# DiT transformer block: adaptive layer norm, 16-head attention, gated GELU MLP

A Trainium2 kernel in Tile, and a series of changes to it. Each change is traced through the code, then its result is given.

A front part computes the modulation vectors, folds the gates into copies of the output weights in DRAM, and projects queries, keys and values for batch 0. The main loop then walks 128 units (batch, query block, head) in four groups each: TensorE makes scores into `ps_s`, ScalarE copies them to one of eight `e` tiles, VectorE subtracts the maximum, ScalarE takes the exponential, and TensorE weighs the values. Between these, `fill` spends a running `credit` on generator steps: batch 1's projections first, then projection and MLP of each finished block, with TensorE output in two `ps_f` banks. A step's matmuls are issued inside `fill`, while its evacuation is a closure in `dones`, called near the end of the iteration. `seq` keeps every engine in program order, and semaphores follow from tracked tile accesses.

## The inputs

The reference program's inputs, by name, type and shape:

~~~text
x: float32 [2, 2048, 576]
cond_1152: float32 [2, 576]
L0_cond_W_qkv: float32 [576, 1728]
L0_cond_b_qkv: float32 [1728]
L0_cond_W_proj: float32 [576, 576]
L0_cond_b_proj: float32 [576]
L0_cond_W_fc1: float32 [576, 2304]
L0_cond_b_fc1: float32 [2304]
L0_cond_W_fc2: float32 [2304, 576]
L0_cond_b_fc2: float32 [576]
L0_cond_W_ada: float32 [576, 3456]
L0_cond_b_ada: float32 [3456]
~~~

## The kernel

This version passes the check below.

~~~python
import math
from contextlib import ExitStack
import concourse.bass as bass
import concourse.tile as tile
from concourse import mybir
from concourse.bass import ds, ts
from concourse.masks import make_identity
from concourse._compat import with_exitstack
F32 = mybir.dt.float32
AF = mybir.ActivationFunctionType
ALU = mybir.AluOpType
AX = mybir.AxisListType
PSUM = bass.MemoryType.PSUM
DRAM = bass.MemoryType.DRAM
P = 128
EPS = 1e-06
@with_exitstack
def dit_block_kernel(
    ctx: ExitStack,
    tc: tile.TileContext,
    x: bass.AP,
    cond: bass.AP,
    w_qkv: bass.AP,
    b_qkv: bass.AP,
    w_proj: bass.AP,
    b_proj: bass.AP,
    w_fc1: bass.AP,
    b_fc1: bass.AP,
    w_fc2: bass.AP,
    b_fc2: bass.AP,
    w_ada: bass.AP,
    b_ada: bass.AP,
    out: bass.AP,
):
    nc = tc.nc
    B, L, C = x.shape
    H = 16
    D = C // H
    FF = w_fc1.shape[1]
    SCALE = D ** (-0.5)
    KC = (C + P - 1) // P
    KL = C - (KC - 1) * P
    CP = KC * P
    QB = 512
    NQB = L // QB
    TB = QB // P
    HA = D + 1
    NF = FF // P
    C2 = C // 2
    HALF = L // 2
    NG = HALF // (2 * P)
    def seq(ins):
        return tc.keep_in_program_order(ins)
    def rows(kc):
        return P if kc < KC - 1 else KL + 1
    def pieces(w):
        return w[0 : (KC - 1) * P].rearrange("(kc p) n -> p kc n", p=P), w[(KC - 1) * P : C]
    const = ctx.enter_context(tc.tile_pool(name="const", bufs=1))
    scratch = ctx.enter_context(tc.tile_pool(name="scratch", bufs=1, space=DRAM))
    qk_d = [scratch.tile([2 * C, L], F32, name=f"qk_d{b}") for b in range(B)]
    v_d = [scratch.tile([L, H * HA], F32, name=f"v_d{b}") for b in range(B)]
    wpr_d = [scratch.tile([C + 1, C], F32, name=f"wpr_d{b}") for b in range(B)]
    w2_d = [scratch.tile([FF, C], F32, name=f"w2_d{b}") for b in range(B)]
    gb_d = [scratch.tile([C], F32, name=f"gb_d{b}") for b in range(B)]
    NB = B * NQB
    o_d = [scratch.tile([C, QB], F32, name=f"o_d{k}") for k in range(NB)]
    sum_d = [scratch.tile([H, QB], F32, name=f"sum_d{k}") for k in range(NB)]
    rec_d = [scratch.tile([H, QB], F32, name=f"rec_d{k}") for k in range(NB)]
    m_d = [scratch.tile([P, TB], F32, name=f"m_d{u}") for u in range(NB * H)]
    ident = const.tile([P, P], F32, name="ident")
    make_identity(nc, ident)
    qscale = const.tile([P, 1], F32, name="qscale")
    nc.vector.memset(qscale, 1.0)
    nc.vector.memset(qscale[0:64, :], SCALE)
    mod = const.tile([P, 4, KC, B], F32, name="mod")
    nc.vector.memset(mod, 0.0)
    nc.vector.memset(mod[KL : KL + 1, :, KC - 1, :], 1.0)
    def stats_of(pool, src, mv, name):
        st = pool.tile([P, 2, nc.vector.BN_STATS_DIM], F32, tag="st", name=f"st_{name}", bufs=4)
        for n in range(2):
            seq(nc.vector.bn_stats(out=st[:, n, :], in_=src[:, ts(n, C2)]))
        seq(nc.vector.bn_aggr(out=mv, in_=st))
    def rstd_of(pool, mvs, name):
        n = mvs.shape[1]
        rs = pool.tile([P, TB], F32, tag="rs", name=f"rs_{name}", bufs=2)
        y = rs[:, :n]
        v = pool.tile([P, TB], F32, tag="va", name=f"va_{name}", bufs=2)[:, :n]
        t = pool.tile([P, TB], F32, tag="te", name=f"te_{name}", bufs=2)[:, :n]
        whole = lambda a: a.bitcast(mybir.dt.int32)
        seq(nc.vector.tensor_scalar_add(v, mvs[:, :, 1], EPS))
        seq(nc.vector.tensor_single_scalar(whole(t), whole(v), 1, op=ALU.arith_shift_right))
        seq(
            nc.vector.tensor_scalar(
                whole(y), whole(t), -1.0, float(0x5F3759DF), op0=ALU.mult, op1=ALU.add
            )
        )
        for _ in range(3):
            seq(nc.vector.tensor_mul(t, y, y))
            seq(nc.vector.scalar_tensor_tensor(t, t, -0.5, v, op0=ALU.mult, op1=ALU.mult))
            seq(nc.vector.scalar_tensor_tensor(y, t, 1.5, y, op0=ALU.add, op1=ALU.mult))
        nm = pool.tile([P, TB], F32, tag="nm", name=f"nm_{name}", bufs=2)
        seq(
            nc.vector.scalar_tensor_tensor(
                nm[:, :n], mvs[:, :, 0], -1.0, rs[:, :n], op0=ALU.mult, op1=ALU.mult
            )
        )
        return rs, nm
    def modulated(dst, pt, norm, kc, b, on_act):
        sc, sh = (mod[:, 2 * norm + i, kc, b : b + 1] for i in range(2))
        if on_act:
            seq(nc.scalar.activation(dst, pt, AF.Identity, bias=sh, scale=sc))
        else:
            seq(nc.vector.tensor_scalar(dst, pt, sc, sh, op0=ALU.mult, op1=ALU.add))
    with ExitStack() as front:
        enter = front.enter_context
        ps_w = enter(tc.tile_pool(name="ps_w", bufs=3, space=PSUM))
        ps_b = enter(tc.tile_pool(name="ps_b", bufs=2, space=PSUM))
        def wide(name):
            return ps_w.tile([P, 2, 512], F32, tag="w", name=name)
        def bank(name):
            return ps_b.tile([P, 512], F32, tag="b", name=name)
        evp = enter(tc.tile_pool(name="ev", bufs=4))
        wq_p = enter(tc.tile_pool(name="wqkv", bufs=1))
        hp = enter(tc.tile_pool(name="h", bufs=2))
        lnp = enter(tc.tile_pool(name="ln", bufs=4))
        ap = enter(tc.tile_pool(name="ada", bufs=1))
        awp = enter(tc.tile_pool(name="ada_w", bufs=2))
        wgp = enter(tc.tile_pool(name="wg", bufs=3))
        c_in = ap.tile([B, CP], F32, name="c_in")
        nc.vector.memset(c_in, 0.0)
        nc.vector.memset(c_in[:, C : C + 1], 1.0)
        c_raw = ap.tile([B, C], F32, name="c_raw")
        seq(nc.sync.dma_start(out=c_raw, in_=cond))
        def load_ada(part):
            cols = ts(part, C)
            wa = awp.tile([P, KC, C], F32, tag="wa", name=f"wa_{part}")
            main, last = pieces(w_ada)
            seq(nc.sync.dma_start(out=wa[:, 0 : KC - 1, :], in_=main[:, :, cols]))
            seq(nc.sync.dma_start(out=wa[0:KL, KC - 1, :], in_=last[:, cols]))
            seq(nc.sync.dma_start(out=wa[KL : KL + 1, KC - 1, :], in_=b_ada[cols].unsqueeze(0)))
            return wa
        def queries_keys_values(b, tb):
            mvs = lnp.tile([P, TB, nc.vector.BN_AGGR_DIM], F32, tag="mv", name=f"mv_{b}_{tb}", bufs=2)
            xts, xns = [], []
            for i in range(TB):
                xt = lnp.tile([P, C], F32, tag="xt", name=f"xt_{b}_{tb}_{i}", bufs=8)
                seq(nc.scalar.dma_start(out=xt, in_=x[b, ts(tb * TB + i, P), :]))
                xts.append(xt)
            yield
            for i in range(TB):
                stats_of(lnp, xts[i], mvs[:, i, :], f"{b}_{tb}_{i}")
            rs, nm = rstd_of(lnp, mvs, f"{b}_{tb}")
            for i in range(TB):
                xn = lnp.tile([P, CP], F32, tag="xn", name=f"xn_{b}_{tb}_{i}", bufs=6)
                seq(nc.vector.memset(xn[:, C:CP], 0.0))
                seq(
                    nc.vector.tensor_scalar(
                        xn[:, 0:C], xts[i], rs[:, i : i + 1], nm[:, i : i + 1],
                        op0=ALU.mult, op1=ALU.add,
                    )
                )
                xns.append(xn)
            yield
            hT = hp.tile([P, KC, QB], F32, tag="hT", name=f"hT_{b}_{tb}")
            for kc in range(KC):
                pt = bank(f"pt_{b}_{tb}_{kc}")
                for i in range(TB):
                    seq(nc.tensor.transpose(pt[:, ts(i, P)], xns[i][:, ts(kc, P)], ident))
                modulated(hT[:, kc, :], pt, 0, kc, b, kc % 2 == 1)
            yield
            for m in range(2 * C // P):
                pq = bank(f"pq_{b}_{tb}_{m}")
                for kc in range(KC):
                    seq(
                        nc.tensor.matmul(
                            pq,
                            lhsT=w_in[: rows(kc), kc, ts(m, P)],
                            rhs=hT[: rows(kc), kc, :],
                            start=(kc == 0),
                            stop=(kc == KC - 1),
                        )
                    )
                ev = evp.tile([P, QB], F32, tag="ev", name=f"ev_{b}_{tb}_{m}")
                if m < C // P:
                    seq(nc.scalar.mul(ev, pq, SCALE))
                elif m == C // P:
                    seq(nc.vector.tensor_scalar_mul(ev, pq, qscale))
                else:
                    seq(nc.vector.tensor_copy(ev, pq))
                seq(nc.sync.dma_start(out=qk_d[b][ts(m, P), ts(tb, QB)], in_=ev))
                yield
            for i in range(TB):
                t = tb * TB + i
                pv = wide(f"pv_{b}_{t}")
                for n in range(2):
                    for kc in range(KC):
                        seq(
                            nc.tensor.matmul(
                                pv[:, n, :C2],
                                lhsT=hT[: rows(kc), kc, ts(i, P)],
                                rhs=w_in[: rows(kc), kc, ds(2 * C + n * C2, C2)],
                                start=(kc == 0),
                                stop=(kc == KC - 1),
                            )
                        )
                vt = evp.tile([P, H, HA], F32, tag="vt", name=f"vt_{b}_{t}", bufs=3)
                seq(nc.vector.memset(vt[:, :, 0:1], 1.0))
                to = vt.rearrange("p (n h) e -> p n h e", n=2)
                for n in range(2):
                    src = pv[:, n, :C2].rearrange("p (h d) -> p h d", d=D)
                    if i % 2:
                        seq(nc.scalar.copy(to[:, n, :, 1:HA], src))
                    else:
                        seq(nc.vector.tensor_copy(to[:, n, :, 1:HA], src))
                seq(nc.sync.dma_start(out=v_d[b][ts(t, P), :], in_=vt.rearrange("p h e -> p (h e)")))
                yield
        stages = [queries_keys_values(0, tb) for tb in range(NQB)]
        next(stages[0])
        was = {0: load_ada(0), 1: load_ada(1)}
        w_in = wq_p.tile([P, KC, 3 * C], F32, name="w_in")
        main, last = pieces(w_qkv)
        for n in range(3):
            cols = ts(n, C)
            to = w_in[:, :, cols]
            by = nc.sync if n else nc.gpsimd
            seq(by.dma_start(out=to[:, 0 : KC - 1, :], in_=main[:, :, cols]))
            seq(by.dma_start(out=to[0:KL, KC - 1, :], in_=last[:, cols]))
            seq(by.dma_start(out=to[KL : KL + 1, KC - 1, :], in_=b_qkv[cols].unsqueeze(0)))
        next(stages[1])
        seq(nc.scalar.activation(c_in[:, 0:C], c_raw, AF.Silu))
        pt = bank("pt_c")
        for kc in range(KC):
            seq(nc.tensor.transpose(pt[:, ts(kc, B)], c_in[:, ts(kc, P)], ident[:B, :B]))
        cT = ap.tile([P, KC, B], F32, name="cT")
        seq(nc.vector.tensor_copy(cT.rearrange("p k b -> p (k b)"), pt[:, 0 : KC * B]))
        c_bc = ap.tile([P, B, KC, P], F32, name="c_bc")
        for b in range(B):
            for kc in range(KC):
                seq(
                    nc.vector.tensor_copy(
                        c_bc[:, b, kc, :], cT[:, kc, b : b + 1].to_broadcast([P, P])
                    )
                )
        def modulation(part):
            wa = was.pop(part)
            pa = bank(f"pa_{part}")
            for fc in range(KC):
                m = P if fc < KC - 1 else KL
                for kc in range(KC):
                    seq(
                        nc.tensor.matmul(
                            pa[:m, ts(fc, B)],
                            lhsT=wa[: rows(kc), kc, ds(fc * P, m)],
                            rhs=cT[: rows(kc), kc, :],
                            start=(kc == 0),
                            stop=(kc == KC - 1),
                        )
                    )
            to = 2 * (part // 3) + (1 - part % 3)
            add = 1.0 if part % 3 == 1 else 0.0
            for m, lo, hi in ((P, 0, KC - 1), (KL, KC - 1, KC)):
                seq(
                    nc.vector.tensor_scalar_add(
                        mod[:m, to, lo:hi, :].rearrange("p k b -> p (k b)"),
                        pa[:m, lo * B : hi * B],
                        add,
                    )
                )
        def gates(part, made):
            wa = was.pop(part)
            for b in range(B):
                pg = wide(f"pg_{part}_{b}")
                for n in range(2):
                    for kc in range(KC):
                        seq(
                            nc.tensor.matmul(
                                pg[:, n, :C2],
                                lhsT=c_bc[: rows(kc), b, kc, :],
                                rhs=wa[: rows(kc), kc, ts(n, C2)],
                                start=(kc == 0),
                                stop=(kc == KC - 1),
                            )
                        )
                g = ap.tile([P, C], F32, name=f"gate_{part}_{b}")
                seq(
                    nc.vector.tensor_copy(
                        g.rearrange("p (i n) -> p i n", i=2), pg[:, :, :C2]
                    )
                )
                made.append(g)
                yield
        def gated(jobs):
            ws = []
            def load(i):
                src, rows_, n = jobs[i][:3]
                w = wgp.tile([P, 3, C], F32, tag="wg_in", name=f"wgi_{i}")
                seq(nc.gpsimd.dma_start(out=w[:rows_, :n, :], in_=src))
                ws.append(w)
            load(0)
            load(1)
            yield
            yield
            for i, (_, rows_, n, gs, dsts) in enumerate(jobs):
                if i + 2 < len(jobs):
                    load(i + 2)
                for b in range(B):
                    wg = wgp.tile([P, 3, C], F32, tag="wg", name=f"wg_{i}_{b}")
                    seq(
                        nc.vector.tensor_mul(
                            wg[:rows_, :n, :],
                            ws[i][:rows_, :n, :],
                            gs[b][:rows_, :].unsqueeze(1).to_broadcast([rows_, n, C]),
                        )
                    )
                    seq(nc.gpsimd.dma_start(out=dsts[b], in_=wg[:rows_, :n, :]))
                    yield
        def later():
            was[2] = load_ada(2)
            was[5] = load_ada(5)
            yield
            yield
            yield
            yield
            g1 = []
            yield from gates(2, g1)
            was[3] = load_ada(3)
            g2 = []
            yield from gates(5, g2)
            was[4] = load_ada(4)
            half = [ap.tile([P, C], F32, name=f"half_{b}") for b in range(B)]
            for b in range(B):
                seq(nc.vector.tensor_scalar_mul(half[b], g2[b], 0.5))
                r = ap.tile([1, C], F32, name=f"b2_{b}")
                seq(nc.gpsimd.dma_start(out=r, in_=b_fc2.unsqueeze(0)))
                seq(nc.vector.tensor_mul(r, r, g2[b][0:1, :]))
                seq(nc.gpsimd.dma_start(out=gb_d[b].unsqueeze(0), in_=r))
            yield
            split = lambda w: [
                (pieces(w)[0][:, kc : kc + 2, :], P, 2) for kc in range(0, KC - 1, 2)
            ] + [(w[(KC - 1) * P : C].unsqueeze(1), KL, 1)]
            to = [split(wpr_d[b]) for b in range(B)]
            jobs = [
                (*job, g1, [to[b][i][0] for b in range(B)])
                for i, job in enumerate(split(w_proj))
            ]
            jobs.append(
                (
                    b_proj.unsqueeze(0).unsqueeze(1), 1, 1, g1,
                    [wpr_d[b][C : C + 1].unsqueeze(1) for b in range(B)],
                )
            )
            src = w_fc2.rearrange("(f p) n -> p f n", p=P)
            dsts = [w2_d[b].rearrange("(f p) n -> p f n", p=P) for b in range(B)]
            for f in range(0, NF, 3):
                at = slice(f, f + 3)
                jobs.append((src[:, at, :], P, 3, half, [d[:, at, :] for d in dsts]))
            yield from gated(jobs)
            modulation(3)
            yield
            modulation(4)
        next(stages[0])
        modulation(0)
        modulation(1)
        rest = later()
        next(rest)
        next(stages[0])
        for n, stage in enumerate(stages):
            if n + 2 < NQB:
                next(stages[n + 2])
            if n + 1 < NQB:
                next(stages[n + 1])
            for i, _ in enumerate(stage):
                next(rest, None)
                if i == 6 and n + 1 < NQB:
                    next(stages[n + 1])
        for _ in rest:
            pass
    NU = NB * H
    with ExitStack() as main_part:
        pool = lambda name, bufs, **kw: main_part.enter_context(
            tc.tile_pool(name=name, bufs=bufs, **kw)
        )
        ps_s = pool("ps_s", 2, space=PSUM)
        ps_f = pool("ps_f", 2, space=PSUM)
        ps_v = pool("ps_v", 1, space=PSUM)
        ep = pool("e", 8)
        kp = pool("k", 2)
        np_ = pool("n", 2)
        bp = pool("blk", 2)
        mp = pool("mlp", 2)
        xp = pool("xn", 4)
        class Unit:
            def __init__(self, u):
                self.u = u
                self.blk, self.h = divmod(u, H)
                self.b, self.qb = divmod(self.blk, NQB)
                self.es = {}
            def load_keys(self):
                u, b, h = self.u, self.b, self.h
                self.kT = kp.tile([P, HALF], F32, tag="kT", name=f"kT_{u}")
                self.qT = kp.tile([P, QB], F32, tag="qT", name=f"qT_{u}")
                for i in range(2):
                    at = ds(64 * i, D)
                    seq(
                        nc.sync.dma_start(
                            out=self.kT[at, :], in_=qk_d[b][ds(C + h * D, D), ts(i, HALF)]
                        )
                    )
                    seq(
                        nc.sync.dma_start(
                            out=self.qT[at, :], in_=qk_d[b][ds(h * D, D), ts(self.qb, QB)]
                        )
                    )
            def load_values(self):
                self.v = kp.tile([P, L // P * HA + 64 - HA], F32, tag="v", name=f"v_{self.u}")
                nt = L // P * HA
                seq(nc.vector.memset(self.v[:, nt:], 0.0))
                seq(
                    nc.sync.dma_start(
                        out=self.v[:, :nt].rearrange("p (t e) -> p t e", e=HA),
                        in_=v_d[self.b].rearrange("(t p) e -> p t e", p=P)[
                            :, :, ds(self.h * HA, HA)
                        ],
                    )
                )
            def scores(self, g):
                e = ep.tile([P, 2, 2, QB], F32, tag="e", name=f"e_{self.u}_{g}")
                self.es[g] = e
                tiles = []
                for j in range(2):
                    s = ps_s.tile([P, 2, 512], F32, tag="s", name=f"s_{self.u}_{g}_{j}")
                    for i in range(2):
                        at = ds(64 * i, D)
                        for c in range(2):
                            seq(
                                nc.tensor.matmul(
                                    s[ts(c, 64), i, :],
                                    lhsT=self.kT[at, ds((2 * g + j) * P + 64 * c, 64)],
                                    rhs=self.qT[at, :],
                                    start=True,
                                    stop=True,
                                )
                            )
                    tiles.append(s)
                return tiles
            def keep(self, g, tiles):
                for j, s in enumerate(tiles):
                    seq(nc.scalar.copy(self.es[g][:, j], s))
            def maxima(self, g):
                one, two = (self.es[g][:, j].rearrange("p i n -> p (i n)") for j in range(2))
                top = lambda out, x, y: seq(nc.vector.tensor_max(out, x, y))
                if g == 0:
                    self.acc = np_.tile([P, 2 * QB], F32, tag="acc", name=f"acc_{self.u}", bufs=1)
                    top(self.acc, one, two)
                    return
                a = self.acc
                top(a, a, one)
                top(a, a, two)
                if g == NG - 1:
                    self.am = a[:, :QB]
                    top(self.am, a[:, :QB], a[:, QB:])
            def turn(self):
                self.pt = bank(f"mt_{self.u}").rearrange("p (i n) -> p i n", i=TB)
                for i in range(TB):
                    seq(
                        nc.tensor.transpose(
                            self.pt[:, i, :],
                            self.am.rearrange("p (n i) -> p i n", i=TB)[:, i, :],
                            ident,
                        )
                    )
            def across(self):
                mx = np_.tile([P, TB], F32, tag="mx", name=f"mx_{self.u}")
                seq(nc.vector.tensor_reduce(out=mx, in_=self.pt, op=ALU.max, axis=AX.X))
                seq(nc.sync.dma_start(out=m_d[self.u], in_=mx))
                self.m = np_.tile([P, QB], F32, tag="m", name=f"m_{self.u}")
                flat = m_d[self.u].rearrange("p i -> (p i)")
                seq(nc.sync.dma_start(out=self.m, in_=flat.partition_broadcast(P)))
            def less(self, g):
                e = self.es[g].rearrange("p j i n -> p (j i) n")
                m = self.m.unsqueeze(1).to_broadcast([P, 4, QB])
                seq(nc.vector.tensor_sub(e, e, m))
            def exps(self, g):
                e = self.es[g].rearrange("p j i n -> p (j i n)")
                seq(nc.scalar.activation(e, e, AF.Exp))
            def weigh(self, g):
                if g == 0:
                    self.av = ps_v.tile([P, 2, 512], F32, tag="av", name=f"av_{self.u}")
                e = self.es.pop(g)
                for j in range(2):
                    for r in range(2):
                        for i in range(2):
                            c = 2 * g + j
                            seq(
                                nc.tensor.matmul(
                                    self.av[ts(i, 64), r, :],
                                    lhsT=self.v[ts(r, 64), ds((c + i * (HALF // P)) * HA, 64)],
                                    rhs=e[ts(r, 64), j, i, :],
                                    start=(c == 0),
                                    stop=(c == HALF // P - 1),
                                )
                            )
            def take(self):
                self.up = np_.tile([P, QB], F32, tag="up", name=f"up_{self.u}", bufs=1)
                seq(nc.scalar.copy(self.up, self.av[:, 0, :]))
                seq(nc.vector.tensor_add(self.up, self.up, self.av[:, 1, :]))
            def store(self):
                o = np_.tile([P, QB], F32, tag="o", name=f"o_{self.u}", bufs=1)
                seq(nc.scalar.copy(o[:HA, :], self.up[64 : 64 + HA, :]))
                seq(nc.vector.tensor_add(o[:HA, :], o[:HA, :], self.up[:HA, :]))
                seq(nc.sync.dma_start(out=o_d[self.blk][ts(self.h, D), :], in_=o[1:HA, :]))
                seq(nc.sync.dma_start(out=sum_d[self.blk][ds(self.h, 1), :], in_=o[0:1, :]))
        NT3 = 3
        state = {"wpr": None, "turn": 0}
        flat_rows = lambda t: t.rearrange("h (a x) -> (h a) x", x=H * QB // P)
        def bank(name):
            return ps_f.tile([P, 512], F32, tag="f", name=name)
        def room(name, n=2):
            if not state["busy"]:
                state["turn"] += 1
                if state["turn"] % 3:
                    t = ps_s.tile([P, 2, 512], F32, tag="s", name=name)
                    return [t[:, i, :] for i in range(2)]
            return [bank(f"{name}_{i}") for i in range(n)]
        def load_cols(key, w, bias, lo, n):
            t = mp.tile([P, KC, 2 * P], F32, tag="w1", name=f"w1_{key}_{lo}")
            main, last = pieces(w)
            cols = ds(lo, n)
            seq(nc.gpsimd.dma_start(out=t[:, 0 : KC - 1, :n], in_=main[:, :, cols]))
            seq(nc.gpsimd.dma_start(out=t[0:KL, KC - 1, :n], in_=last[:, cols]))
            seq(
                nc.gpsimd.dma_start(out=t[KL : KL + 1, KC - 1, :n], in_=bias[cols].unsqueeze(0))
            )
            return t
        def load_square(key, src):
            if state["wpr"] is None or state["wpr"][0] != key:
                t = bp.tile([P, KC, C], F32, tag="wpr", name=f"wpr_{key}", bufs=1)
                rest, bias = src
                main = rest[0 : (KC - 1) * P].rearrange("(kc p) n -> p kc n", p=P)
                seq(nc.gpsimd.dma_start(out=t[:, 0 : KC - 1, :], in_=main))
                seq(nc.gpsimd.dma_start(out=t[0:KL, KC - 1, :], in_=rest[(KC - 1) * P : C]))
                seq(nc.gpsimd.dma_start(out=t[KL : KL + 1, KC - 1, :], in_=bias))
                state["wpr"] = (key, t)
            return state["wpr"][1]
        def load_x(key, b, qb):
            xs = []
            for i in range(TB):
                t = bp.tile([P, C], F32, tag="x2", name=f"x2_{key}_{i}", bufs=8)
                seq(nc.gpsimd.dma_start(out=t, in_=x[b, ts(qb * TB + i, P), :]))
                xs.append(t)
            return xs
        def normed(key, xs, mvs):
            xns, by = [], []
            def make(lo, hi):
                if not by:
                    by.extend(rstd_of(bp, mvs, key))
                rs, nm = by
                for i in range(lo, hi):
                    xn = xp.tile([P, CP], F32, tag="xn", name=f"xn_{key}_{i}")
                    seq(nc.vector.memset(xn[:, C:CP], 0.0))
                    seq(
                        nc.scalar.activation(
                            xn[:, 0:C], xs[i], AF.Identity,
                            bias=nm[:, i : i + 1], scale=rs[:, i : i + 1],
                        )
                    )
                    xns.append(xn)
            half = TB // 2
            return xns, [lambda: make(0, half), lambda: make(half, TB)]
        def turned(key, xns, norm, b):
            h2 = bp.tile([P, KC, QB], F32, tag="big", name=f"h_{key}")
            def piece(kc):
                pt = room(f"pt_{key}_{kc}", 1)[0]
                for i in range(TB):
                    seq(nc.tensor.transpose(pt[:, ts(i, P)], xns[i][:, ts(kc, P)], ident))
                return 0.5, lambda: modulated(h2[:, kc, :], pt, norm, kc, b, True)
            return h2, [lambda kc=kc: piece(kc) for kc in range(KC)]
        lights = []
        ready = {}
        def lit():
            while lights:
                cost, take = lights.pop(0)()
                yield cost if lights else 1.0, take
        made = {}
        def tokens(b, tb):
            key = f"q{b}_{tb}"
            xs = load_x(key, b, tb)
            mvs = bp.tile([P, TB, nc.vector.BN_AGGR_DIM], F32, tag="mv", name=f"mv_{key}")
            yield
            yield
            for i in range(0, TB, 2):
                stats_of(bp, xs[i], mvs[:, i, :], f"{key}_{i}")
                stats_of(bp, xs[i + 1], mvs[:, i + 1, :], f"{key}_{i + 1}")
                yield
            made[key], steps = normed(key, xs, mvs)
            for f in steps:
                f()
                yield
        def projections(b, tb):
            key = f"q{b}_{tb}"
            wv = load_square("v", (w_qkv[:, 2 * C :], b_qkv[2 * C :].unsqueeze(0)))
            pairs = [(m, min(2, 2 * C // P - m)) for m in range(0, 2 * C // P, 2)]
            ws = {m: load_cols(key, w_qkv, b_qkv, m * P, n * P) for m, n in pairs[:2]}
            if key not in ready:
                ready[key] = turned(key, made.pop(key), 0, b)
                lights.extend(ready[key][1])
            last = tb == NQB - 1
            yield from lit()
            hT = ready.pop(key)[0]
            def next_ready():
                return len(work) > 1 and work[1][0] is None
            def values(i):
                pv = room(f"pv_{key}_{i}")
                for n in range(2):
                    for kc in range(KC):
                        seq(
                            nc.tensor.matmul(
                                pv[n][:, :C2],
                                lhsT=hT[: rows(kc), kc, ts(i, P)],
                                rhs=wv[: rows(kc), kc, ts(n, C2)],
                                start=(kc == 0),
                                stop=(kc == KC - 1),
                            )
                        )
                def take():
                    t = mp.tile([P, 2 * QB], F32, tag="gT", name=f"vt_{key}_{i}", bufs=5)
                    vt = t[:, : H * HA].rearrange("p (n h e) -> p n h e", n=2, h=H // 2)
                    seq(nc.vector.memset(vt[:, :, :, 0:1], 1.0))
                    for n in range(2):
                        src = pv[n][:, :C2].rearrange("p (h d) -> p h d", d=D)
                        seq(nc.scalar.copy(vt[:, n, :, 1:HA], src))
                    seq(
                        nc.gpsimd.dma_start(
                            out=v_d[b][ts(tb * TB + i, P), :], in_=t[:, : H * HA]
                        )
                    )
                return 4.95, take
            if last:
                for i in range(TB):
                    step = values(i)
                    if i == TB - 1:
                        squares(0)
                    yield step
            steps = []
            for at, (m, n) in enumerate(pairs):
                w = ws.pop(m)
                ev = mp.tile([P, 2, QB], F32, tag="gT", name=f"ev_{key}_{m}", bufs=5)
                for j in range(n):
                    pq = room(f"pq_{key}_{m}_{j}", 1)[0]
                    for kc in range(KC):
                        seq(
                            nc.tensor.matmul(
                                pq,
                                lhsT=w[: rows(kc), kc, ts(j, P)],
                                rhs=hT[: rows(kc), kc, :],
                                start=(kc == 0),
                                stop=(kc == KC - 1),
                            )
                        )
                    def take(m=m, n=n, j=j, src=pq, ev=ev, f=steps.pop(0) if steps else None):
                        by = SCALE if m + j < C // P else qscale if m + j == C // P else 1.0
                        seq(nc.scalar.activation(ev[:, j, :], src, AF.Copy, scale=by))
                        if j == n - 1:
                            to = qk_d[b][ds(m * P, n * P), ts(tb, QB)]
                            seq(
                                nc.gpsimd.dma_start(
                                    out=to.rearrange("(j p) q -> p j q", p=P), in_=ev[:, :n, :]
                                )
                            )
                        if f is not None:
                            f()
                    if j == n - 1 and at + 2 < len(pairs):
                        m2, n2 = pairs[at + 2]
                        ws[m2] = load_cols(key, w_qkv, b_qkv, m2 * P, n2 * P)
                    yield 4.27, take
                if last and at + 3 == len(pairs) and next_ready():
                    yield from begin(0)
                    steps = list(begun[0][1])
            if last:
                return
            for i in range(TB):
                yield values(i)
                if i == 0 and next_ready():
                    to = f"q{b}_{tb + 1}"
                    ready[to] = turned(to, made.pop(to), 0, b)
                    lights.extend(ready[to][1])
        outs = {}
        later = []
        def flush():
            for f in later:
                f()
            later.clear()
        def squares(k):
            b = k // NQB
            return load_square(f"p{b}", (wpr_d[b][0:C], wpr_d[b][C : C + 1]))
        def gather(k):
            sums = bp.tile([P, H * QB // P], F32, tag="sums", name=f"sums_{k}")
            seq(nc.gpsimd.dma_start(out=sums, in_=flat_rows(sum_d[k])))
            oT = bp.tile([P, KC, QB], F32, tag="big", name=f"oT_{k}")
            outs[k] = oT
            seq(
                nc.gpsimd.dma_start(
                    out=oT[:, 0 : KC - 1, :],
                    in_=o_d[k][0 : (KC - 1) * P].rearrange("(kc p) n -> p kc n", p=P),
                )
            )
            seq(nc.gpsimd.dma_start(out=oT[0:KL, KC - 1, :], in_=o_d[k][(KC - 1) * P : C]))
            seq(nc.gpsimd.memset(oT[KL : KL + 1, KC - 1, :], 1.0))
            yield
            yield
            seq(nc.vector.reciprocal(sums, sums))
            seq(nc.gpsimd.dma_start(out=flat_rows(rec_d[k]), in_=sums))
            yield
            recs = []
            for kc in range(KC + 2):
                if kc < KC:
                    m = P if kc < KC - 1 else KL
                    r = bp.tile([P, QB], F32, tag="r", name=f"r_{k}_{kc}", bufs=3)
                    f = kc * P
                    while f < kc * P + m:
                        n = min(D - f % D, kc * P + m - f)
                        seq(
                            nc.sync.dma_start(
                                out=r[ds(f - kc * P, n), :],
                                in_=rec_d[k][f // D, :].partition_broadcast(n),
                            )
                        )
                        f += n
                    recs.append((r, m))
                if kc >= 2:
                    r, m = recs[kc - 2]
                    seq(nc.vector.tensor_mul(oT[:m, kc - 2, :], oT[:m, kc - 2, :], r[:m, :]))
                yield
        begun = {}
        def load_w1(k, f):
            return load_cols(f"b{k}", w_fc1, b_fc1, f * P, 2 * P)
        def begin(k):
            b, qb = divmod(k, NQB)
            oT = outs.pop(k)
            wpr = squares(k)
            x2s = load_x(f"b{k}", b, qb)
            mvs = bp.tile([P, TB, nc.vector.BN_AGGR_DIM], F32, tag="mv", name=f"mv2_{k}")
            xns, steps = normed(f"b{k}", x2s, mvs)
            begun[k] = (x2s, steps, xns)
            for i in range(TB):
                po = room(f"po_{k}_{i}")
                for n in range(2):
                    for kc in range(KC):
                        seq(
                            nc.tensor.matmul(
                                po[n][:, :C2],
                                lhsT=oT[: rows(kc), kc, ts(i, P)],
                                rhs=wpr[: rows(kc), kc, ts(n, C2)],
                                start=(kc == 0),
                                stop=(kc == KC - 1),
                            )
                        )
                def residual(i=i, po=po):
                    for n in range(2):
                        to = x2s[i][:, ts(n, C2)]
                        seq(nc.vector.tensor_add(to, po[n][:, :C2], to))
                    stats_of(bp, x2s[i], mvs[:, i, :], f"2_{k}_{i}")
                yield 4.95, residual
            if k + 1 < NB and (k + 1) // NQB != b:
                squares(k + 1)
        def block(k):
            b, qb = divmod(k, NQB)
            if k not in begun:
                yield from begin(k)
                for f in begun[k][1]:
                    yield 0.0, f
            x2s, _, xns = begun.pop(k)
            w1s = {f: load_w1(k, f) for f in (0, 2)}
            w2m = w2_d[b].rearrange("(f p) n -> p f n", p=P)
            w2s = {}
            def load_w2(f):
                t = mp.tile([P, 2, C], F32, tag="w2", name=f"w2_{k}_{f}", bufs=NF // NT3 // 2)
                seq(nc.gpsimd.dma_start(out=t, in_=w2m[:, f : f + 2, :]))
                w2s[f] = t
            for f in range(0, NF // NT3, 2):
                load_w2(f)
            if k not in ready:
                ready[k] = turned(f"b{k}", xns, 1, b)
                lights.extend(ready[k][1])
            yield from lit()
            h2 = ready.pop(k)[0]
            gb = xp.tile([P, CP], F32, tag="xn", name=f"gb_{k}")[:, :C]
            seq(nc.gpsimd.dma_start(out=gb, in_=gb_d[b].partition_broadcast(P)))
            extra = [
                lambda i=i: seq(nc.vector.tensor_add(x2s[i], x2s[i], gb)) for i in range(TB)
            ]
            per = NF // NT3
            gTs = {}
            def up_to(f):
                w1 = w1s.pop(f)
                gT = mp.tile([P, 2, QB], F32, tag="gT", name=f"gT_{k}_{f}", bufs=5)
                gTs[f] = gT
                for j in range(2):
                    pf = room(f"pf_{k}_{f}_{j}", 1)[0]
                    for kc in range(KC):
                        seq(
                            nc.tensor.matmul(
                                pf,
                                lhsT=w1[: rows(kc), kc, ts(j, P)],
                                rhs=h2[: rows(kc), kc, :],
                                start=(kc == 0),
                                stop=(kc == KC - 1),
                            )
                        )
                    def first(j=j, src=pf):
                        seq(nc.scalar.copy(gT[:, j, :], src))
                        if j == 0:
                            if f and extra:
                                extra.pop(0)()
                            return
                        t = mp.tile([P, 2, QB], F32, tag="th", name=f"th_{k}_{f}", bufs=1)
                        seq(nc.scalar.activation(t, gT, AF.Square, scale=0.044715**0.5))
                        seq(
                            nc.vector.scalar_tensor_tensor(
                                t, t, 1.0, gT, op0=ALU.add, op1=ALU.mult
                            )
                        )
                        def second():
                            seq(nc.scalar.activation(t, t, AF.Tanh, scale=(2.0 / math.pi) ** 0.5))
                            seq(
                                nc.vector.scalar_tensor_tensor(
                                    gT, t, 1.0, gT, op0=ALU.add, op1=ALU.mult
                                )
                            )
                        later.append(second)
                    if j == 1 and f + 4 < NF:
                        w1s[f + 4] = load_w1(k, f + 4)
                    yield 4.27, first
            def down(part):
                f0 = part * per
                for i in range(TB):
                    py = room(f"py_{k}_{part}_{i}")
                    for n in range(2):
                        for j in range(per):
                            f = f0 + j
                            seq(
                                nc.tensor.matmul(
                                    py[n][:, :C2],
                                    lhsT=gTs[f - f % 2][:, f % 2, ts(i, P)],
                                    rhs=w2s[f - f % 2][:, f % 2, ts(n, C2)],
                                    start=(j == 0),
                                    stop=(j == per - 1),
                                )
                            )
                    def add(i=i, py=py):
                        for n in range(2):
                            to = x2s[i][:, ts(n, C2)]
                            seq(nc.vector.tensor_add(to, py[n][:, :C2], to))
                        if part == NT3 - 1:
                            seq(
                                nc.gpsimd.dma_start(
                                    out=out[b, ts(qb * TB + i, P), :], in_=x2s[i]
                                )
                            )
                    if i == TB - 1:
                        for f in range(f0 + per, min(NF, f0 + 2 * per), 2):
                            load_w2(f)
                    yield 5.94, add
            for f in range(0, NF, 2):
                yield from up_to(f)
                if f and f % per == 0:
                    yield from down(f // per - 1)
            steps = []
            if len(work) > 1 and work[1][2] == k + 1 and work[1][0] is None:
                yield from begin(k + 1)
                steps = list(begun[k + 1][1])
            flush()
            ahead = bool(steps)
            for i, (cost, add) in enumerate(down(NT3 - 1)):
                def both(add=add, f=steps.pop(0) if steps else None):
                    add()
                    if f is not None:
                        f()
                yield cost, both
                if i == 1 and ahead:
                    ready[k + 1] = turned(f"b{k + 1}", begun[k + 1][2], 1, (k + 1) // NQB)
                    lights.extend(ready[k + 1][1])
        units = [Unit(u) for u in range(NU)]
        AHEAD = NG + 3
        RATE = 2.66
        work = [[tokens(1, tb), projections(1, tb), None] for tb in range(NQB)]
        credit = -50.0
        state["busy"] = True
        units[0].load_keys()
        while work[0][0] is not None:
            if next(work[0][0], 0) == 0:
                work[0][0] = None
        def advance():
            for item in work[:2]:
                if item[0] is not None:
                    if next(item[0], 0) == 0:
                        item[0] = None
                    return
        def fill(floor):
            nonlocal credit
            credit = min(credit + RATE, 20.0)
            advance()
            cost, dones = 0.0, []
            while work and credit > floor and len(dones) < 2 and cost < 1.0:
                if work[0][0] is not None:
                    break
                step = next(work[0][1], None)
                if step is None:
                    work.pop(0)
                    continue
                credit -= step[0]
                cost += step[0]
                dones.append(step[1])
            return cost, dones
        for G in range(-AHEAD, NU * NG + 1):
            u, g = divmod(G, NG)
            su, sg = divmod(G + AHEAD, NG)
            if sg == 1 and su + 1 < NU:
                units[su + 1].load_keys()
            if g == 1 and -1 <= u and u + 1 < NU:
                units[u + 1].load_values()
            tiles = units[su].scores(sg) if su < NU else None
            if tiles:
                units[su].keep(sg, tiles)
            cu, cg = divmod(G - 1 + AHEAD, NG)
            chain = cg == NG - 1 and 0 <= cu < NU
            cost, dones = fill(99.0 if chain else -99.0 if G < 0 or g % 2 == 0 else RATE)
            if g % 2 and not dones:
                for _ in range(1 if chain else 2):
                    if lights:
                        cost, done = lights.pop(0)()
                        credit -= cost
                        dones.append(done)
            lu, lg = divmod(G + 1, NG)
            if tiles and lg == 0:
                units[su].maxima(sg)
            if 0 <= G + 1 < NU * NG:
                units[lu].less(lg)
                units[lu].exps(lg)
            if 0 <= G < NU * NG:
                units[u].weigh(g)
            if chain:
                units[cu].turn()
                units[cu].across()
            if tiles and lg != 0:
                units[su].maxima(sg)
            flush()
            for done in dones:
                done()
            if 0 <= G < NU * NG and g == NG - 1:
                units[u].take()
                def store(done=units[u]):
                    done.store()
                    if done.h == H - 1:
                        k = done.blk
                        work.append([gather(k), block(k), k])
                later.append(store)
        state["busy"] = False
        while work:
            credit = 8.0
            flush()
            while work[0][0] is not None:
                advance()
            _, dones = fill(0.0)
            if lights:
                dones.append(lights.pop(0)()[1])
            for done in dones:
                done()
_INS = [
    "x",
    "cond_1152",
    "L0_cond_W_qkv",
    "L0_cond_b_qkv",
    "L0_cond_W_proj",
    "L0_cond_b_proj",
    "L0_cond_W_fc1",
    "L0_cond_b_fc1",
    "L0_cond_W_fc2",
    "L0_cond_b_fc2",
    "L0_cond_W_ada",
    "L0_cond_b_ada",
]
_OUTS = [((2, 2048, 576), "float32")]
def kernel(**inputs):
    import numpy as _np
    import concourse.bacc as _bacc
    import concourse.tile as _tile
    from concourse import mybir as _mybir
    from concourse.bass_utils import run_bass_kernel_spmd as _run
    nc = _bacc.Bacc("TRN2", target_bir_lowering=False, num_devices=1)
    arrays, args = {}, []
    for name in _INS:
        a = _np.ascontiguousarray(inputs[name])
        arrays[f"in_{name}_dram"] = a
        args.append(
            nc.dram_tensor(
                f"in_{name}_dram", a.shape, _mybir.dt.from_np(a.dtype), kind="ExternalInput"
            ).ap()
        )
    for i, (shape, dtype) in enumerate(_OUTS):
        dt = _mybir.dt.from_np(_np.dtype(dtype))
        args.append(nc.dram_tensor(f"out_{i}_dram", shape, dt, kind="ExternalOutput").ap())
    with _tile.TileContext(nc) as tc:
        dit_block_kernel(tc, *args)
    r = _run(nc, [arrays], core_ids=[0])
    got = tuple(r.results[0][f"out_{i}_dram"] for i in range(len(_OUTS)))
    return got[0]
~~~

## The check

Each version is built for the chip and then run in the instruction-level simulator with its race detector on. The run must end, and the outputs must be finite and agree with the reference within bounds. A version can fail by a data race (a PSUM bank conflict among them), a semaphore race, a deadlock, NaN or inf, wrong values, a read of memory that it has not written, or a refusal by the build. The simulator fills memory that was never written with NaN and refuses most reads of bytes that still belong to an earlier tile. Tile gives a tile its slot at its first write; tiles of one tag take their slots in the order in which the code first writes them, while other ready work may be reordered; a deadlock over slots is found when the kernel is built.

## Change 1, to the kernel above

~~~diff
--- before.py
+++ after.py
@@ -830,7 +830,7 @@
                         later.append(second)
                     if j == 1 and f + 4 < NF:
                         w1s[f + 4] = load_w1(k, f + 4)
-                    yield 4.27, first
+                    yield (4.29, first, last) if j == 0 else (3.43, first)
             def down(part):
                 f0 = part * per
                 for i in range(TB):
@@ -869,7 +869,8 @@
             if len(work) > 1 and work[1][2] == k + 1 and work[1][0] is None:
                 yield from begin(k + 1)
                 steps = list(begun[k + 1][1])
-            flush()
+            else:
+                flush()
             ahead = bool(steps)
             for i, (cost, add) in enumerate(down(NT3 - 1)):
                 def both(add=add, f=steps.pop(0) if steps else None):
@@ -881,10 +882,11 @@
                     ready[k + 1] = turned(f"b{k + 1}", begun[k + 1][2], 1, (k + 1) // NQB)
                     lights.extend(ready[k + 1][1])
         units = [Unit(u) for u in range(NU)]
-        AHEAD = NG + 3
-        RATE = 2.66
+        AHEAD = 2 * NG
+        RATE = 2.55
+        lasts = []
         work = [[tokens(1, tb), projections(1, tb), None] for tb in range(NQB)]
-        credit = -50.0
+        credit = -10.0
         state["busy"] = True
         units[0].load_keys()
         while work[0][0] is not None:
~~~

This change raises `AHEAD` to `2 * NG`, retunes costs and credit, adds an unread third element to `up_to`'s yields, and skips `flush()` in `block` when `begin(k + 1)` ran. Two things are to be checked: whether each `e` tile finds a free slot among the eight of `ep` without a wait cycle, and whether every `second` is issued before `down(NT3 - 1)` reads its `gT`.

With `AHEAD = 2 * NG`, iteration G copies group G+8 into a new `e` tile while groups G to G+7 hold all eight slots. That copy waits for `weigh` of group G, later in the same iteration. Before it TensorE has `scores`, whose `s` slots `keep` of G+7 freed, and `fill`'s matmuls, whose banks and operands come from earlier iterations. Only `else: flush()` would queue ScalarE work behind the copy for a matmul of the same `fill`. `gather(k + 1)` enters at G = 64k+128 and ends 11 advances later; batch 1's projections (244.92) and block 0's first 139.8 put its test near G = 146, and a block costs 163.06 to 163.56 against 163.2 earned per 64 iterations, so block k's test falls past 64k+140. Up to k = 5 `begin(k + 1)` runs; later tests fall in the drain, which has no `keep`. No cycle forms.

The last `second` joins `later` when `first` of f = 16 runs. `begin(k + 1)` yields four steps of 4.95, each ending its `fill`, and every iteration calls `flush()`. Without `begin`, the `else` issues it. `down(NT3 - 1)` comes after either.

Verdict: it passes the check.

Result: the version passed the check.

## Change 2, to the kernel above

~~~diff
--- before.py
+++ after.py
@@ -924,7 +924,7 @@
                 units[su].keep(sg, tiles)
             cu, cg = divmod(G - 1 + AHEAD, NG)
             chain = cg == NG - 1 and 0 <= cu < NU
-            cost, dones = fill(99.0 if chain else -99.0 if G < 0 or g % 2 == 0 else RATE)
+            cost, dones = fill(-8.0 if G < 0 or g % 2 == 0 else RATE)
             if g % 2 and not dones:
                 for _ in range(1 if chain else 2):
                     if lights:
@@ -962,7 +962,7 @@
             while work[0][0] is not None:
                 advance()
             _, dones = fill(0.0)
-            if lights:
+            if lights and not dones[0:1]:
                 dones.append(lights.pop(0)()[1])
             for done in dones:
                 done()
~~~

This change replaces `fill`'s chain-dependent floors with -8.0 or `RATE`, and makes the final drain pop a light only when `fill` returned nothing. Two things are to be checked: whether the transposes reading one `tokens` group's `xn` tiles are issued before the next group reuses those slots, and whether `turn` can get a `ps_f` bank when `fill` has issued work in the same iteration.

`tokens(1, 0)` finishes before the loop, so its four `xn` tiles hold all four slots of `xp`. `fill` calls `advance()` every iteration, and the fifth advance of `tokens(1, 1)`, at G = -3, runs `make(0, half)`: a VectorE `memset` that opens a new `xn` tile, then a ScalarE `activation` into it. The transposes that free the old tiles are lights, listed only once `projections(1, 0)` starts. `fill` needs credit above -8.0 for that, and -50 + 2.66n passes it at n = 16, which is G = 8.

`seq` holds engine order. The `activation` waits for the slot, so ScalarE never reaches `keep` of unit 1, group 1, issued at G = -2. That group's two tiles keep both `ps_s` slots, and at G = -1 TensorE stops at `scores` of group 2. The transposes from G = 8 on stand behind it, and only they release `xn`. The circle is closed.

`turn` decides nothing: at G = -3, 1 and 5 `fill` has issued no work to share the banks.

Verdict: it deadlocks.

Result: the version deadlocked.

~~~text
DeadlockException: Deadlock detected!
Tile w1_q1_0_512_2306 (needed by I-2307, InstDMACopy from kernel.py::529) is waiting for a slot of tag 'w1' of pool 'mlp' (bufs=2); all of that tag's slots are held by w1_q1_0_0_2048, w1_q1_0_256_2052.
Tile xn_q1_1_0_1716 (needed by I-1717, InstMemset from kernel.py::560) is waiting for a slot of tag 'xn' of pool 'xn' (bufs=4); all of that tag's slots are held by xn_q1_0_0_1579, xn_q1_0_1_1582, xn_q1_0_2_1585, xn_q1_0_3_1588.
Tile s_1_2_0_1762 (needed by I-1763, InstMatmult from kernel.py::436) is waiting for a slot of tag 's' of pool 'ps_s' (bufs=2); all of that tag's slots are held by s_1_1_0_1741, s_1_1_1_1746.
If the tiles on a line above must be live at the same time, raise bufs= for their tag or give some of them another tag.
  line 1003, in kernel: with _tile.TileContext(nc) as tc:
~~~

## Change 3, to the kernel above

~~~diff
--- before.py
+++ after.py
@@ -577,10 +577,10 @@
             return h2, [lambda kc=kc: piece(kc) for kc in range(KC)]
         lights = []
         ready = {}
-        def lit():
+        def lit(alone=False):
             while lights:
                 cost, take = lights.pop(0)()
-                yield cost if lights else 1.0, take
+                yield cost if lights or not alone else 1.0, take
         made = {}
         def tokens(b, tb):
             key = f"q{b}_{tb}"
@@ -962,7 +962,7 @@
             while work[0][0] is not None:
                 advance()
             _, dones = fill(0.0)
-            if lights:
+            if lights and not dones[0:1]:
                 dones.append(lights.pop(0)()[1])
             for done in dones:
                 done()
~~~

This change gives `lit` an `alone` flag, default false, so the last light yields its own cost instead of 1.0, and limits light popping in the final drain. Two things are to be checked: whether the last `modulated` write of `hT` or `h2` is issued before any matmul reading it, and whether every entry of `lights` is still issued during the drain.

Each light issues its transposes at once and leaves `modulated`, the write of one chunk of `hT`, to `dones`. With `alone` false the last light yields 0.5, so `cost < 1.0` still holds with one done, and the same `fill` issues matmuls that read chunk 4 before its write is issued.

In `projections(1, 3)` this closes a circle. Credit is still below `RATE`, so steps fall on even iterations. The five lights are listed at G = 64; G = 65 and 69 pop one each, G = 67 two, and G = 70 issues the fifth and then `values(0)`. The two `ps_f` banks go to `pt` and `pv[0]`; `pv[1]` waits. `pt` is freed by `modulated`, which must wait for the chunk-4 reads already issued, those of `pv[1]` included. `pv[0]` is freed by `take`, behind `modulated` on ScalarE.

`projections(1, 0)` likewise reads an unwritten chunk 4 at G = -5, but slots are checked at build, before a run. The drain is not at fault: `lit` still empties `lights`.

Verdict: it deadlocks.

Result: the version deadlocked.

~~~text
DeadlockException: Deadlock detected!
Tile pv_q1_3_0_1_4782 (needed by I-4788, InstMatmult from kernel.py::617) is waiting for a slot of tag 'f' of pool 'ps_f' (bufs=2); all of that tag's slots are held by pt_q1_3_4_0_4776, pv_q1_3_0_0_4781.
If the tiles on a line above must be live at the same time, raise bufs= for their tag or give some of them another tag.
  line 1003, in kernel: with _tile.TileContext(nc) as tc:
~~~

## Change 4, to the kernel above

~~~diff
--- before.py
+++ after.py
@@ -604,7 +604,6 @@
             if key not in ready:
                 ready[key] = turned(key, made.pop(key), 0, b)
                 lights.extend(ready[key][1])
-            last = tb == NQB - 1
             yield from lit()
             hT = ready.pop(key)[0]
             def next_ready():
@@ -635,6 +634,7 @@
                         )
                     )
                 return 4.95, take
+            last = tb == NQB - 1
             if last:
                 for i in range(TB):
                     step = values(i)
@@ -884,7 +884,7 @@
         AHEAD = NG + 3
         RATE = 2.66
         work = [[tokens(1, tb), projections(1, tb), None] for tb in range(NQB)]
-        credit = -50.0
+        credit = 12.0
         state["busy"] = True
         units[0].load_keys()
         while work[0][0] is not None:
@@ -924,7 +924,7 @@
                 units[su].keep(sg, tiles)
             cu, cg = divmod(G - 1 + AHEAD, NG)
             chain = cg == NG - 1 and 0 <= cu < NU
-            cost, dones = fill(99.0 if chain else -99.0 if G < 0 or g % 2 == 0 else RATE)
+            cost, dones = fill(-8.0 if G < 0 or g % 2 == 0 else RATE)
             if g % 2 and not dones:
                 for _ in range(1 if chain else 2):
                     if lights:
@@ -962,7 +962,7 @@
             while work[0][0] is not None:
                 advance()
             _, dones = fill(0.0)
-            if lights:
+            if lights and not dones[0:1]:
                 dones.append(lights.pop(0)()[1])
             for done in dones:
                 done()
~~~

This change moves the assignment of `last`, starts `credit` at 12.0, replaces `fill`'s chain-dependent floors, and limits light popping in the final drain. Two things are to be checked: whether `last` is assigned before every use in `projections`, and whether `turn` can get its `ps_f` bank in a chain iteration without waiting on an evacuation queued behind `across`.

`last = tb == NQB - 1` now stands after the definition of `values`, which does not read it, and directly before its first use, `if last:`. Nothing in `projections` sees it unassigned.

Credit starts at 12.0 and gains 2.66 per iteration from G = -7. The lights at -7 to -5 cost 3.0 and the nine query and key steps at -4 to 4 cost 38.43, so at G = 5 it is 12 + 13 * 2.66 - 41.43 = 5.15. That passes `RATE`, the floor for odd g, and `fill` issues `values(0)`, whose `pv` takes both `ps_f` banks. G = 5 is also a chain iteration, with cu = 2 and cg = 3, so `turn` asks for a third bank.

The `pv` banks are freed by the `nc.scalar.copy` calls in `take`, into a tile that gets its slot at the VectorE memset of `vt`. `take` runs in `dones`, after `across`, and `seq` puts that memset behind `tensor_reduce`, which reads the output of `turn`. Transposes, bank, copies, memset and reduce each wait for the next, and the reduce waits for the transposes.

Verdict: it deadlocks.

Result: the version deadlocked.

~~~text
DeadlockException: Deadlock detected!
Tile mt_2_2100 (needed by I-2101, InstMatmult from kernel.py::466) is waiting for a slot of tag 'f' of pool 'ps_f' (bufs=2); all of that tag's slots are held by pv_q1_0_0_0_2078, pv_q1_0_0_1_2079.
If the tiles on a line above must be live at the same time, raise bufs= for their tag or give some of them another tag.
  line 1003, in kernel: with _tile.TileContext(nc) as tc:
~~~

## Change 5, to the kernel above

~~~diff
--- before.py
+++ after.py
@@ -74,7 +74,8 @@
     nc.vector.memset(qscale[0:64, :], SCALE)
     mod = const.tile([P, 4, KC, B], F32, name="mod")
     nc.vector.memset(mod, 0.0)
-    nc.vector.memset(mod[KL : KL + 1, :, KC - 1, :], 1.0)
+    nc.vector.memset(mod[KL : KL + 1, 0:2, KC - 1, :], 1.0)
+    b1 = const.tile([P, NF], F32, name="b1")
     def stats_of(pool, src, mv, name):
         st = pool.tile([P, 2, nc.vector.BN_STATS_DIM], F32, tag="st", name=f"st_{name}", bufs=4)
         for n in range(2):
@@ -258,10 +259,13 @@
                     )
             to = 2 * (part // 3) + (1 - part % 3)
             add = 1.0 if part % 3 == 1 else 0.0
-            for m, lo, hi in ((P, 0, KC - 1), (KL, KC - 1, KC)):
+            spans = [(0, P, 0, KC - 1), (0, KL, KC - 1, KC)]
+            if part // 3:
+                spans.append((64, KL, KC - 1, KC))
+            for at, m, lo, hi in spans:
                 seq(
                     nc.vector.tensor_scalar_add(
-                        mod[:m, to, lo:hi, :].rearrange("p k b -> p (k b)"),
+                        mod[at : at + m, to, lo:hi, :].rearrange("p k b -> p (k b)"),
                         pa[:m, lo * B : hi * B],
                         add,
                     )
~~~

This change sets row `KL` of `mod` to 1.0 only for the first norm, declares `b1`, and also writes the second norm's last chunk to partitions from 64. Two things are to be checked: whether `tensor_scalar_add` may read `pa` from partition 0 while writing `mod` from partition 64, and whether row `KL` of `h2` is still 1.0 where the matmul pairs it with `b_fc1`.

The added span reads `pa[:m, lo * B : hi * B]`, one PSUM tensor, with an immediate, and writes `mod` from partition 64. The Trainium skill's page "VectorE: DVE Perf Modes" makes an output start quadrant differing from the previous one a cause for holding an instruction, and ties the hang to two SBUF tensor inputs. The write is legal, and partitions 64 to 127 of planes 2 and 3 get the values of features 512 to 575.

Columns `xn[:, C:CP]` are set to 0.0, so row KL = 64 of the transposed chunk 4 is 0, and `modulated` leaves only its shift there. With 1.0 in plane 3 that row is 1.0. Now the memset covers planes `0:2`, and part 3 (`to` = 3) puts the second norm's shift of feature 512 into row 64. `rows(4)` is 65, so the `up_to` matmuls pair this row with `b_fc1`, loaded at `t[KL : KL + 1, KC - 1, :n]`. The bias enters every fc1 output multiplied by that shift instead of by 1.0. The first norm keeps its ones, `b1` is never read, and the MLP comes out wrong.

Verdict: it gives wrong values.

Result: the version gave wrong values.

~~~text
output 0 (2, 2048, 576): relative error 6.562e-02 (under 2e-2 is asked for); farthest at (1, 320, 273): -0.10350119322538376 for -0.99642014503479
~~~

## Change 6, to the kernel above

~~~diff
--- before.py
+++ after.py
@@ -962,7 +962,7 @@
             while work[0][0] is not None:
                 advance()
             _, dones = fill(0.0)
-            if lights:
+            if lights and not dones[0:1]:
                 dones.append(lights.pop(0)()[1])
             for done in dones:
                 done()
~~~

This change makes the final drain pop an extra light only when `fill` returned no work. Two things are to be checked: whether every light is issued and its `modulated` write precedes the `up_to` matmuls that read `h2`, and whether two lights taken in one `fill` get slots from `room` without waiting on their own evacuations.

`block` runs `yield from lit()`, a `while lights` loop, before `h2 = ready.pop(k)[0]`, so a light that the new condition leaves is issued there. The drain sets `credit = 8.0`, which 2.66 raises to 10.66 above the floor 0.0, and five lights go out as two, two and one. The last yields 1.0, which ends `cost < 1.0`; `for done in dones` then issues its `modulated`, and only a later `fill` resumes `block` at the `up_to` matmuls. Every write of `h2` is issued before its reads.

In the drain `state["busy"]` is False, so `room` gives a light one `ps_s` tile on two turns of three and one `ps_f` bank on the third. Each pool has two slots. All evacuations of one iteration are issued in its `dones`, before the next `fill`, so no tile with a later reader is left when that `fill` starts. Two lights need at most two slots of one tag, and no third joins them now, because `dones` is not empty. Neither light waits for an evacuation issued after it.

Verdict: it passes the check.

Result: the version passed the check.

## Change 7, on top of change 6

~~~diff
--- before.py
+++ after.py
@@ -884,7 +884,7 @@
         AHEAD = NG + 3
         RATE = 2.66
         work = [[tokens(1, tb), projections(1, tb), None] for tb in range(NQB)]
-        credit = -50.0
+        credit = 12.0
         state["busy"] = True
         units[0].load_keys()
         while work[0][0] is not None:
~~~

This change starts `credit` at 12.0 instead of -50.0, so that `fill` can issue projection work on more of the early iterations. Two things are to be checked: whether `begin(0)` is issued only after `gather(0)` has finished, whichever generator runs it, and whether the added steps leave `ps_f` banks and `xn` slots free in the order the code first writes them.

Inside `projections(1, 3)` `begin(0)` needs `next_ready()`: `len(work) > 1` and `work[1][0] is None`. There `work[1]` can only be block 0's entry, and its first element becomes None when `gather(0)` is exhausted. Otherwise `block(0)` runs it, and `fill` breaks while `work[0][0] is not None`. Either way `outs[0]` and its scaled chunks are issued before `begin(0)`. Where block k's test now comes before `gather(k + 1)` has ended, `flush()` issues the last `second` and `block(k + 1)` runs `begin` itself; with `AHEAD = NG + 3` groups G to G+6 leave one `e` slot free, so ScalarE reaches the flushed work.

Credit is capped at 20.0, so `fill(99.0)` issues nothing in a chain iteration: one light plus `turn` makes two `ps_f` banks. Elsewhere a `fill` takes one two-bank step (`values`, `begin` or `down`), one single-bank step, two lights, or the two `make` steps of a `block` that ran `begin` itself, which use no bank; the last light's 1.0 ends it. All evacuations follow in that iteration's `dones`.

For `xn`, the lights of `projections(1, 0)` go out at G = -7 to -5, and `make` for the next group runs at G = -3. Afterwards the `fill` that pops a finished `projections` issues up to two lights, and `make` is the fifth advance from there. The four iterations between hold fills at g = 0 and g = 2, floor -99.0, with room for four more. Six cover the five lights, so the slots are released in order.

Verdict: it passes the check.

Result: the version passed the check.
